# A change to a kernel

A Trainium2 kernel in Tile for eight cores. Each change is traced through the code before it is run; then its result is given, and at the end why.

## The inputs

From the reference program:

~~~python
kernel_name = 'mk_adj_resnorm_d1_adj_1024_871dae'
_drawn_inputs = setup_float32
def setup_float32(seed: int = 0):
    np.random.seed(seed)
    _w = jnp.asarray
    def _rec_inputs():
        import jax
        import jax.numpy as jnp
        _gk = jax.random.key(0)
        x = -0.0002928 + 1 * jax.random.normal(jax.random.fold_in(_gk, 1), (4096, 1024), jnp.float32)
        _a = jax.random.bernoulli(jax.random.fold_in(_gk, 2), 0.00195312, (4096, 4096))
        _af = _a.astype(jnp.float32)
        adj = _af
        return x, adj
    x, adj = _rec_inputs()
    def _L0_gnn_setup():
        import jax, jax.numpy as jnp
        import numpy as np
        N = 4096
        D_IN = 1024
        H = 16
        DH = D_IN // H
        ALPHA = 0.2
        MASK_VAL = -65500.0
        key = jax.random.key(0)
        ks = jax.random.split(key, 7)
        x = jax.random.normal(ks[0], (N, D_IN), dtype=jnp.float32)
        adj = jax.random.randint(ks[1], (N, N), 0, 2).astype(jnp.float32)
        s = 1.0 / np.sqrt(D_IN)
        W_seq = jax.random.normal(ks[2], (D_IN, D_IN), dtype=jnp.float32) * s
        a1 = jax.random.normal(ks[3], (DH,), dtype=jnp.float32) / np.sqrt(DH)
        a2 = jax.random.normal(ks[4], (DH,), dtype=jnp.float32) / np.sqrt(DH)
        W_out = jax.random.normal(ks[5], (D_IN, D_IN), dtype=jnp.float32) * s
        b_out = jax.random.normal(ks[6], (D_IN,), dtype=jnp.float32) * 0.01
        return {'x': x, 'adj': adj, 'W_seq': W_seq, 'a1': a1, 'a2': a2, 'W_out': W_out, 'b_out': b_out}
    _L0_gnn_all = _L0_gnn_setup()
    _L0_gnn_in = {k: v for k, v in _L0_gnn_all.items() if k in ('W_seq', 'a1', 'a2', 'W_out', 'b_out', )}
    del _L0_gnn_all
    return {
        "x": x,
        "adj": adj,
        "L0_gnn_W_seq": _L0_gnn_in["W_seq"],
        "L0_gnn_a1": _L0_gnn_in["a1"],
        "L0_gnn_a2": _L0_gnn_in["a2"],
        "L0_gnn_W_out": _L0_gnn_in["W_out"],
        "L0_gnn_b_out": _L0_gnn_in["b_out"],
    }
def setup_float32(seed=0):
    import zlib
    import numpy as np
    out = dict(_drawn_inputs(seed))
    spreads = {}
    factors = {'L0_gnn_b_out': 6.668}
    for name, (base, spread) in spreads.items():
        noise = np.random.default_rng([zlib.crc32(name.encode()), seed]).standard_normal(out[name].shape)
        drawn = base * np.exp(spread * noise) if base else spread * noise
        out[name] = jnp.asarray(drawn.astype(out[name].dtype))
    for name, factor in factors.items():
        out[name] = (out[name] * factor).astype(out[name].dtype)
    return out
def setup_inputs():
    return {k: jnp.asarray(v).astype(jnp.bfloat16) for k, v in setup_float32(0).items()}
~~~

## The kernel

This version passes the check below.

~~~python
from collections import deque
import concourse.bass as bass
from concourse import mybir
from concourse.masks import make_identity
from concourse.replica_groups import get_cc_xor_peer_info
ALU = mybir.AluOpType
ACTF = mybir.ActivationFunctionType
AX = mybir.AxisListType
BF = mybir.dt.bfloat16
F32 = mybir.dt.float32
F16 = mybir.dt.float16
U32 = mybir.dt.uint32
U16 = mybir.dt.uint16
N, D, H, DH = 4096, 1024, 16, 64
RT = 4
ET = 9
K = 32
F = D + 2 * H
ALPHA = 0.2
GROUPS = [list(range(8))]
def input_shard_spec():
    r = ("core_a", "core_b", "hbm")
    return {"x": (r, None), "adj": (r, None)}
def _rank0_route(arm):
    rank = arm.logical % 8
    peer = get_cc_xor_peer_info(arm.logical, rank, node_id_4=arm.node_id_4)
    route = dict(pid=peer.peer_pid, routing_id=peer.peer_routing_id, dma_engine_mask=peer.peer_dma_mask)
    return rank, route
def _arrivals_at_rank0():
    return [bin(get_cc_xor_peer_info(r, r, node_id_4=0).peer_dma_mask).count("1") for r in range(1, 8)]
def kernel(tc, ins, outs):
    nc = tc.nc
    x, adj = ins["x"], ins["adj"]
    w_seq, w_out = ins["L0_gnn_W_seq"], ins["L0_gnn_W_out"]
    a1, a2, b_out = ins["L0_gnn_a1"], ins["L0_gnn_a2"], ins["L0_gnn_b_out"]
    out = outs[0]
    table = nc.dram_tensor("seq_table", [8, 512, F], U16)
    table_rows = table[:, :, :].flatten().rearrange("(a b) -> a b", b=F)
    lands = [nc.dram_tensor(f"land{t}", [8, 128, D], BF) for t in range(RT)]
    on0 = nc.sync.partition_id() == 0
    ET_ = mybir.EngineType
    ordered = {ET_.PE, ET_.Activation, ET_.DVE, ET_.Pool}
    with (
        tc.sbuf_pool(name="const", bufs=1) as cp,
        tc.sbuf_pool(name="work", bufs=1) as wp,
        tc.psum_pool(name="big", bufs=3) as pb,
        tc.psum_pool(name="small", bufs=2) as ps,
        tc.manual_schedule(engines=ordered),
    ):
        nc.scalar.preload_act_table_set("natural_log_exp_and_others")
        xt = [cp.tile([128, D], BF, name=f"x{t}") for t in range(RT)]
        wseq = wp.tile([128, 8, D], BF, name="wseq", tag="b16", bufs=2)
        WT = wp.tile([128, 8, 8, 128], BF, name="WT", tag="b16", bufs=2)
        ad = [wp.tile([128, N], BF, name=f"ad{t}", tag="b8", bufs=10) for t in range(RT)]
        wv = w_seq[:, :].rearrange("(k p) n -> p k n", p=128)
        def load_x(t):
            nc.sync.dma_start(out=xt[t][:], in_=x[t * 128:(t + 1) * 128, :])
        def load_adj(t):
            nc.sync.dma_start(out=ad[t][:], in_=adj[t * 128:(t + 1) * 128, :])
        acol = cp.tile([128, 2], BF, name="acol")
        load_adj(0)
        load_x(0)
        for q in range(4):
            nc.sync.dma_start(out=wseq[:, 2 * q:2 * q + 2, :], in_=wv[:, 2 * q:2 * q + 2, :])
            if q == 0:
                for i, av in enumerate((a1, a2)):
                    for hh in range(2):
                        nc.sync.dma_start(out=acol[hh * DH:(hh + 1) * DH, i:i + 1], in_=av[:].unsqueeze(1))
        for t in range(1, RT):
            load_x(t)
        for t in range(1, RT):
            load_adj(t)
        bo = cp.tile([2, D], BF, name="bo")
        nc.vector.memset(bo[:], 1.0)
        nc.scalar.dma_start(out=bo[0:1, :], in_=b_out[:].unsqueeze(0))
        ident = cp.tile([128, 128], BF, name="ident")
        make_identity(nc, ident[:])
        ablk = cp.tile([128, 2, 2], BF, name="ablk")
        nc.vector.memset(ablk[:], 0.0)
        seg_iota = cp.tile([128, 256], BF, name="seg_iota")
        nc.gpsimd.iota(seg_iota[:], [[1, 256]], base=1, channel_multiplier=0, allow_small_or_imprecise_dtypes=True)
        seg_base = cp.tile([128, 16, 8], F32, name="seg_base")
        nc.gpsimd.iota(seg_base[:], [[256, 16], [0, 8]], base=0, channel_multiplier=0, allow_small_or_imprecise_dtypes=True)
        upper = cp.tile([128, 128], BF, name="upper")
        nc.gpsimd.memset(upper[:], 1.0)
        nc.gpsimd.affine_select(out=upper[:], in_=upper[:], compare_op=ALU.is_gt, fill=0.0, base=0, pattern=[[1, 128]], channel_multiplier=-1)
        iota_e = cp.tile([128, ET * 128], F16, name="iota_e")
        nc.gpsimd.iota(iota_e[:], [[1, ET * 128]], base=0, channel_multiplier=0, allow_small_or_imprecise_dtypes=True)
        iota_k = cp.tile([128, K], F32, name="iota_k")
        nc.gpsimd.iota(iota_k[:], [[1, K]], base=0, channel_multiplier=0, allow_small_or_imprecise_dtypes=True)
        epos = cp.tile([128, ET], F32, name="epos")
        nc.gpsimd.iota(epos[:], [[128, ET]], base=0, channel_multiplier=1, allow_small_or_imprecise_dtypes=True)
        ones_r = cp.tile([2, 128], BF, name="ones_r")
        nc.vector.memset(ones_r[:], 1.0)
        ones32 = cp.tile([32, 128], F32, name="ones32")
        nc.vector.memset(ones32[:], 1.0)
        identf = cp.tile([128, 128], F32, name="identf")
        nc.vector.tensor_copy(identf[:], ident[:])
        V = cp.tile([128, RT, K + 1 + H], F32, name="V")
        mine = cp.tile([128, RT, F], U16, name="mine")
        s2v = mine[:, :, D:F].bitcast(F32)
        s2own = cp.tile([128, RT, H], F32, name="s2own")
        s2all = cp.tile([128, 8, RT, H], F32, name="s2all")
        wa = cp.tile([128, 8, 2, 8, 2], BF, name="wa")
        wout = wp.tile([128, 8, D], BF, name="wout", tag="b16", bufs=2)
        xT = [None] * RT
        def x_transpose(t):
            pt = ps.tile([128, 8, 128], BF, name="sm")
            for k in range(8):
                nc.tensor.transpose(pt[:, k, :], xt[t][:, k * 128:(k + 1) * 128], ident[:])
            xT[t] = wp.tile([128, 8, 128], BF, name=f"xT{t}")
            nc.scalar.copy(xT[t][:], pt[:])
        def fold_scores(fill):
            pwa = ps.tile([128, 8, 8, 2, 2], F32, name="sm")
            for g in range(4):
                pt = pb.tile([128, 2, 8, 128], BF, name="mm")
                for kk in range(2):
                    for c in range(8):
                        nc.tensor.transpose(pt[:, kk, c, :], wseq[:, 2 * g + kk, c * 128:(c + 1) * 128], ident[:])
                nc.scalar.copy(WT[:, 2 * g, :, :], pt[:, 0, :, :])
                nc.scalar.copy(WT[:, 2 * g + 1, :, :], pt[:, 1, :, :])
                if g:
                    fold_mm(pwa, g - 1)
            project_seq(0)
            fold_mm(pwa, 3)
            fill(4)
            for q in range(2):
                nc.vector.tensor_copy(wa[:, :, q, :, :], pwa[:, :, :, q, :])
        def fold_mm(pwa, g):
            for k in (2 * g, 2 * g + 1):
                for c in range(8):
                    nc.tensor.matmul(pwa[:, k, c, :, :].rearrange("p a b -> p (a b)"), WT[:, k, c, :], ablk[:].rearrange("p a b -> p (a b)"), start=True, stop=True)
        def project_seq(t):
            sq = pb.tile([128, D], F32, name="mm")
            for k in range(8):
                for hf in range(2):
                    nc.tensor.matmul(sq[:, hf * 512:(hf + 1) * 512], xT[t][:, k, :], wseq[:, k, hf * 512:(hf + 1) * 512], start=(k == 0), stop=(k == 7))
            dst = mine[:, t, 0:D].bitcast(BF)
            nc.scalar.copy(dst.rearrange("p (d h) -> p h d", h=H), sq[:].rearrange("p (h d) -> p h d", h=H))
        def project_scores(t):
            sp = ps.tile([128, 2, H], F32, name="sm")
            for k in range(8):
                nc.tensor.matmul(sp[:].rearrange("p a b -> p (a b)"), xT[t][:, k, :], wa[:, k, :, :, :].rearrange("p q c b -> p (q c b)"), start=(k == 0), stop=(k == 7))
            nc.scalar.copy(s2v[:, t, :], sp[:, 1, :])
            nc.scalar.copy(s2own[:, t, :], sp[:, 1, :])
            nc.scalar.copy(V[:, t, K + 1:], sp[:, 0, :])
        st = [dict() for _ in range(RT)]
        s1e = [cp.tile([128, ET, H], F32, name=f"s1e{t}") for t in range(RT)]
        jidx = [cp.tile([128, ET], U32, name=f"ji{t}") for t in range(RT)]
        onehot = [cp.tile([128, ET, 128], BF, name=f"oh{t}") for t in range(RT)]
        def encode(t, eng, lo=0, hi=16):
            e3 = ad[t][:].rearrange("p (s c) -> p s c", s=16)[:, lo:hi, :]
            eng.tensor_tensor(e3, e3, seg_iota[:].unsqueeze(1).to_broadcast([128, hi - lo, 256]), ALU.mult)
        def segment(t, s):
            if s == 0:
                st[t]["sl"] = wp.tile([128, 16, 8], F32, name="sl", bufs=2)
            nc.vector.max(st[t]["sl"][:, s, :], ad[t][:, s * 256:(s + 1) * 256])
        def slots(t):
            sl = st[t]["sl"]
            mk = wp.tile([128, 16, 8], F32, name="mk", bufs=2)
            deg = wp.tile([128, 1], F32, name="deg", bufs=4)
            degb = wp.tile([128, 1], BF, name="degb", bufs=4)
            half = wp.tile([128, 1], F32, name="half", bufs=4)
            nc.vector.tensor_scalar(mk[:], sl[:], 0.0, None, ALU.is_gt)
            yield 1
            nc.vector.tensor_reduce(deg[:], mk[:].rearrange("p a b -> p (a b)"), AX.X, ALU.add)
            nc.vector.tensor_tensor(mk[:], mk[:], seg_base[:], ALU.mult)
            nc.vector.tensor_copy(degb[:], deg[:])
            nc.vector.tensor_tensor(sl[:], sl[:], mk[:], ALU.add)
            nc.vector.tensor_scalar(half[:], deg[:], 0.5, -0.5, ALU.mult, ALU.add)
            st[t].update(degb=degb, half=half)
            yield 1
            cur = sl[:].rearrange("p a b -> p (a b)")
            for r in range(K // 8):
                nc.vector.max(V[:, t, 8 * r:8 * r + 8], cur)
                yield 1
                if r < K // 8 - 1:
                    nx = wp.tile([128, 128], F32, name="nx", bufs=4)
                    nc.vector.match_replace(nx[:], V[:, t, 8 * r:8 * r + 8], cur, 0.0)
                    cur = nx[:]
                    yield 1
        def ranges(t):
            half = st[t]["half"]
            po = ps.tile([128, 512], F32, name="sm")
            nc.tensor.matmul(po[:, 0:1], upper[:], st[t]["degb"][:], start=True, stop=True)
            yield 1
            nmid = wp.tile([128, 1], F32, name="nmid", bufs=4)
            nc.vector.scalar_tensor_tensor(nmid[:], po[:, 0:1], -1.0, half[:], ALU.mult, ALU.subtract)
            nc.vector.tensor_copy(V[:, t, K:K + 1], po[:, 0:1])
            dist = wp.tile([128, ET * 128], F16, name="dist", bufs=2)
            nc.scalar.activation(dist[:], iota_e[:], ACTF.Abs, bias=nmid[:])
            vh = wp.tile([128, 2, K + 1 + H], BF, name="vh", bufs=2)
            yield 1
            nc.vector.tensor_copy(vh[:, 0, :], V[:, t, :])
            yield 1
            nc.vector.tensor_tensor(vh[:, 1, :], V[:, t, :], vh[:, 0, :], ALU.subtract)
            yield 3
            OT = wp.tile([128, ET, 128], BF, name="OT", bufs=2)
            nc.vector.tensor_scalar(OT[:].rearrange("p a b -> p (a b)"), dist[:], half[:], None, ALU.is_le)
            st[t].update(OT=OT, vh=vh)
        def spread(t):
            OT, vh = st[t]["OT"], st[t]["vh"]
            ev = ps.tile([128, ET, K + 1 + H], F32, name="sm")
            for e in range(ET):
                for q in range(2):
                    nc.tensor.matmul(ev[:, e, :], OT[:, e, :], vh[:, q, :], start=(q == 0), stop=(q == 1))
            pt = pb.tile([128, 2048], BF, name="mm")
            for e in range(ET):
                nc.tensor.transpose(pt[:, e * 128:(e + 1) * 128], OT[:, e, :], ident[:])
            nc.scalar.copy(s1e[t][:], ev[:, :, K + 1:])
            nc.scalar.copy(onehot[t][:].rearrange("p a b -> p (a b)"), pt[:, 0:ET * 128])
            st[t]["ev"] = ev
            yield 5
        def pick(t):
            ev = st[t]["ev"]
            ke = wp.tile([128, ET], F32, name="ke", bufs=2)
            nc.vector.tensor_tensor(ke[:], epos[:], ev[:, :, K], ALU.subtract)
            yield 1
            sel = wp.tile([128, ET, K], F32, name="sel", bufs=2)
            nc.vector.tensor_tensor(sel[:], iota_k[:].unsqueeze(1).to_broadcast([128, ET, K]), ke[:].unsqueeze(2).to_broadcast([128, ET, K]), ALU.is_equal)
            yield 1
            nc.vector.tensor_tensor(sel[:], sel[:], ev[:, :, 0:K], ALU.mult)
            yield 1
            jf = wp.tile([128, ET], F32, name="jf", bufs=2)
            nc.vector.tensor_reduce(jf[:], sel[:], AX.X, ALU.add)
            yield 1
            nc.vector.tensor_scalar(jidx[t][:], jf[:], 1.0, 0.0, ALU.subtract, ALU.max)
        mbc = cp.tile([128, 2 * H], F32, name="mbc")
        def score_range():
            mm2 = wp.tile([128, 2, H], F32, name="mm2")
            s2r = s2all[:].rearrange("p r t h -> p h (r t)")
            nc.vector.tensor_reduce(mm2[:, 1, :], s2r, AX.X, ALU.min)
            nc.vector.tensor_reduce(mm2[:, 0, :], s2r, AX.X, ALU.max)
            nc.vector.tensor_scalar(mm2[:, 1, :], mm2[:, 1, :], -1.0, None, ALU.mult)
            pm = ps.tile([32, 128], F32, name="sm")
            nc.tensor.transpose(pm[:], mm2[:].rearrange("p a b -> p (a b)"), identf[:])
            yield 3
            mx = wp.tile([32, 1], F32, name="mx")
            nc.vector.tensor_reduce(mx[:], pm[:], AX.X, ALU.max)
            yield 1
            dg = wp.tile([32, 32], F32, name="dg")
            nc.vector.tensor_scalar(dg[:], identf[0:32, 0:32], mx[:], None, ALU.mult)
            pm2 = ps.tile([128, 32], F32, name="sm")
            nc.tensor.matmul(pm2[:], ones32[:], dg[:], start=True, stop=True)
            yield 3
            nc.vector.tensor_copy(mbc[:], pm2[:])
        CH = 3
        def gathers(t):
            gs = []
            for c in range(ET // CH):
                G = wp.tile([128, CH, F], U16, name="G", tag="b8", bufs=10)
                for q in range(CH):
                    e = CH * c + q
                    nc.gpsimd.indirect_dma_start(G[:, q, :], None, table_rows, bass.IndirectOffsetOnAxis(ap=jidx[t][:, e:e + 1], axis=0), bounds_check=N - 1, oob_is_err=False)
                gs.append(G)
            st[t]["gs"] = gs
        def weigh(t, parts=1):
            u = wp.tile([128, ET, H], F32, name="u", bufs=2)
            lm = wp.tile([128, ET, H], F32, name="lm", bufs=2)
            w = wp.tile([128, ET, H], BF, name="w", bufs=3)
            st[t]["w"] = w
            nc.vector.tensor_tensor(lm[:], s1e[t][:], mbc[:, 0:H].unsqueeze(1).to_broadcast([128, ET, H]), ALU.add)
            nc.vector.scalar_tensor_tensor(lm[:], lm[:], ALPHA, lm[:], ALU.mult, ALU.max)
            for p in range(parts):
                for c in range(p * 3 // parts, (p + 1) * 3 // parts):
                    cs = slice(CH * c, CH * c + CH)
                    nc.vector.tensor_tensor(u[:, cs, :], st[t]["gs"][c][:, :, D:F].bitcast(F32), s1e[t][:, cs, :], ALU.add)
                ps_ = slice(p * ET // parts, (p + 1) * ET // parts)
                yield 1
                nc.vector.scalar_tensor_tensor(u[:, ps_, :], u[:, ps_, :], ALPHA, u[:, ps_, :], ALU.mult, ALU.max)
                yield 1
                nc.vector.tensor_tensor(u[:, ps_, :], u[:, ps_, :], lm[:, ps_, :], ALU.subtract)
                nc.scalar.activation(w[:, ps_, :], u[:, ps_, :], ACTF.Exp)
                yield 2
        on_pool = [(2, 7), (2, 8), (3, 6), (3, 7), (3, 8)]
        def pool_scale(t):
            for u, e in on_pool:
                if u == t:
                    gv = st[t]["gs"][e // CH][:, e % CH, 0:D].bitcast(BF).rearrange("p (d h) -> p d h", h=H)
                    nc.gpsimd.tensor_tensor(gv, gv, st[t]["w"][:, e, :].unsqueeze(1).to_broadcast([128, DH, H]), ALU.mult)
        def attend(t, e):
            if e == 0:
                st[t]["acc"] = pb.tile([128, D], F32, name="mm")
                st[t]["den"] = ps.tile([128, H], F32, name="sm")
            acc, den, w, G = st[t]["acc"], st[t]["den"], st[t]["w"], st[t]["gs"][e // CH]
            q = e % CH
            gv = G[:, q, 0:D].bitcast(BF).rearrange("p (d h) -> p d h", h=H)
            if (t, e) not in on_pool:
                nc.vector.tensor_tensor(gv, gv, w[:, e, :].unsqueeze(1).to_broadcast([128, DH, H]), ALU.mult)
            for hf in range(2):
                nc.tensor.matmul(acc[:, hf * 512:(hf + 1) * 512], onehot[t][:, e, :], G[:, q, hf * 512:(hf + 1) * 512].bitcast(BF), start=(e == 0), stop=(e == ET - 1))
            nc.tensor.matmul(den[:], onehot[t][:, e, :], w[:, e, :], start=(e == 0), stop=(e == ET - 1))
        def normalize(t):
            rd = wp.tile([128, H], F32, name="rd", bufs=2)
            nc.vector.tensor_scalar(rd[:], st[t]["den"][:], 1e-30, None, ALU.max)
            nc.vector.reciprocal(rd[:], rd[:])
            hid = wp.tile([128, D], BF, name="hid", bufs=2)
            nc.vector.tensor_tensor(hid[:].rearrange("p (h d) -> p d h", h=H), st[t]["acc"][:].rearrange("p (d h) -> p d h", h=H), rd[:].unsqueeze(1).to_broadcast([128, DH, H]), ALU.mult)
            pt = ps.tile([128, 8, 128], BF, name="sm")
            for k in range(8):
                nc.tensor.transpose(pt[:, k, :], hid[:, k * 128:(k + 1) * 128], ident[:])
            hT = wp.tile([128, 8, 128], BF, name="hT", bufs=2)
            nc.scalar.copy(hT[:], pt[:])
            st[t]["hT"] = hT
        def outproj(t, parts, between=lambda: None):
            hT = st[t]["hT"]
            neg = wp.tile([128, D], F32, name="neg")
            ex = wp.tile([128, D], BF, name="ex", bufs=2)
            n = D // parts
            pos = []
            for p in range(parts):
                po = pb.tile([128, n], F32, name="mm")
                pos.append(po)
                for k in range(8):
                    for q in range(0, n, 512):
                        nc.tensor.matmul(po[:, q:q + 512], hT[:, k, :], wout[:, k, p * n + q:p * n + q + 512], start=(k == 0), stop=False)
                for q in range(0, n, 512):
                    nc.tensor.matmul(po[:, q:q + 512], ones_r[:], bo[:, p * n + q:p * n + q + 512], start=False, stop=True)
                sl = slice(p * n, (p + 1) * n)
                nc.scalar.activation(neg[:, sl], po[:], ACTF.Relu, scale=-1.0, bias=1.0)
                between()
                nc.scalar.activation(ex[:, sl], neg[:, sl], ACTF.Exp, scale=-1.0)
            st[t].update(po=pos, ex=ex)
        def residual(t, parts=1):
            po, ex = st[t]["po"], st[t]["ex"]
            y = wp.tile([128, D], BF, name="y", bufs=2)
            sm = wp.tile([128, 6], F32, name="sm6", bufs=2)
            for p in range(parts):
                sl = slice(p * D // parts, (p + 1) * D // parts)
                nc.vector.tensor_tensor(y[:, sl], po[p][:], ex[:, sl], ALU.max)
                nc.vector.scalar_tensor_tensor(y[:, sl], y[:, sl], 1.0, xt[t][:, sl], ALU.mult, ALU.add, accum_out=sm[:, 4 + p:5 + p])
            if parts == 2:
                nc.vector.tensor_tensor(sm[:, 4:5], sm[:, 4:5], sm[:, 5:6], ALU.add)
            nc.vector.tensor_scalar(sm[:, 1:2], sm[:, 4:5], -1.0 / D, None, ALU.mult)
            nc.scalar.activation(ex[:], y[:], ACTF.Square, bias=sm[:, 1:2], accum_out=sm[:, 2:3])
            st[t].update(y=y, sm=sm)
        def variance(t):
            sm = st[t]["sm"]
            nc.vector.tensor_scalar(sm[:, 2:3], sm[:, 2:3], 1.0 / D, 1e-5, ALU.mult, ALU.add)
            nc.scalar.activation(sm[:, 2:3], sm[:, 2:3], ACTF.Ln)
            nc.scalar.activation(sm[:, 3:4], sm[:, 2:3], ACTF.Exp, scale=-0.5)
        def scale(t):
            y, sm = st[t]["y"], st[t]["sm"]
            o = wp.tile([128, D], BF, name="o", bufs=3)
            nc.vector.tensor_scalar(o[:], y[:], sm[:, 1:2], sm[:, 3:4], ALU.add, ALU.mult)
            st[t]["o"] = o
        with tc.collective(replica_groups=GROUPS, shared_outs=[table[:, :, :], s2all[:]], sems=RT + 1) as cc:
            def send(t):
                return cc.remote_dma_broadcast_einops(table[:, t * 128:(t + 1) * 128, :], mine[:, t, :], remote_sem=cc.sems[t], repeat="R p f -> S R p f")
            fillers = deque()
            def fill(n):
                for _ in range(n):
                    if fillers:
                        fillers.popleft()()
            def run(*stages):
                for stage in stages:
                    for n in stage:
                        fill(n)
            def merge(*stages):
                live = list(stages)
                while live:
                    for stage in list(live):
                        n = next(stage, None)
                        if n is None:
                            live.remove(stage)
                        else:
                            yield n - 1
            def queue_tile(t, enc):
                if enc:
                    for lo in range(8 if t == 3 else 0, 16, 4):
                        fillers.append(lambda lo=lo: encode(t, nc.vector, lo, lo + 4))
                for q in range(16):
                    fillers.append(lambda q=q: segment(t, q))
            def project(t):
                project_seq(t)
                project_scores(t)
            x_transpose(0)
            queue_tile(0, True)
            fill(4)
            for hh in range(2):
                nc.vector.tensor_copy(ablk[hh * DH:(hh + 1) * DH, :, hh], acol[hh * DH:(hh + 1) * DH, :])
            fill(99)
            run(slots(0))
            queue_tile(1, True)
            fold_scores(fill)
            project_scores(0)
            inc = send(0)
            encode(3, nc.gpsimd, 0, 8)
            for t in range(1, RT):
                x_transpose(t)
            project(1)
            send(1)
            project(2)
            send(2)
            project(3)
            inc2 = cc.remote_dma_broadcast_einops(s2all[:].rearrange("p r t h -> p r (t h)"), s2own[:].rearrange("p t h -> p (t h)"), remote_sem=cc.sems[RT], repeat="R p f -> S p R f")
            send(3)
            fill(99)
            queue_tile(2, True)
            run(slots(1))
            fill(99)
            queue_tile(3, True)
            run(slots(2), merge(ranges(0), ranges(1)), spread(0), merge(pick(0), spread(1)))
            cc.wait_inc(cc.sems[RT], inc2, acquire=[s2all[:]])
            fill(99)
            rng = score_range()
            fillers.extend([lambda: next(rng, None)] * 4)
            run(merge(pick(1), slots(3)))
            fill(99)
            for t in range(RT):
                cc.wait_inc(cc.sems[t], inc, acquire=[table[:, t * 128:(t + 1) * 128, :]])
        arrivals = _arrivals_at_rank0()
        out_v = out[:, :].rearrange("(r t p) f -> t r p f", t=RT, p=128)
        gathers(0)
        gathers(1)
        nc.gpsimd.dma_start(out=wout[:], in_=w_out[:, :].rearrange("(k p) n -> p k n", p=128))
        with tc.collective(replica_groups=GROUPS, shared_outs=[l[:, :, :] for l in lands], sems=RT + 6) as cc:
            def ship(t):
                o = st[t]["o"]
                for arm in tc.SwitchCoreId([mybir.EngineType.Pool], n=128):
                    rank, route = _rank0_route(arm)
                    if rank:
                        cc.remote_dma(lands[t][rank, :, :], o[:], remote_sem=cc.sems[t + rank - 1 if t == RT - 1 else t], **route)
                    elif t == 0:
                        cc.wait_entry_barrier(synchronizes=[lands[t][:, :, :]])
                nc.sync.dma_start(out=out_v[t][0], in_=o[:], cond=on0, cond_hint=True)
            def store(t):
                if t < RT - 1:
                    for arm in tc.SwitchCoreId([mybir.EngineType.Pool], n=128):
                        if arm.logical % 8 == 0:
                            cc.wait_inc(cc.sems[t], sum(arrivals), acquire=[lands[t][:, :, :]])
                    nc.sync.dma_start(out=out_v[t][1:8], in_=lands[t][1:8, :, :], cond=on0, cond_hint=True)
                else:
                    for r in range(1, 8):
                        for arm in tc.SwitchCoreId([mybir.EngineType.Pool], n=128):
                            if arm.logical % 8 == 0:
                                cc.wait_inc(cc.sems[t + r - 1], arrivals[r - 1], acquire=[lands[t][r, :, :]])
                        nc.sync.dma_start(out=out_v[t][r], in_=lands[t][r, :, :], cond=on0, cond_hint=True)
            attends = deque(lambda e=e: attend(0, e) for e in range(ET))
            first = weigh(0, 3)
            fillers.extend(([lambda: next(first, None)] * 3 + [lambda: attends.popleft()()] * 3) * 3)
            run(merge(ranges(2), ranges(3)), spread(2), pick(2), spread(3), pick(3))
            fill(99)
            gathers(2)
            gathers(3)
            run(weigh(1))
            for e in range(2):
                attend(1, e)
            normalize(0)
            for e in range(2, ET):
                attend(1, e)
            run(weigh(2))
            pool_scale(2)
            outproj(0, 1)
            for t in range(1, RT + 1):
                def edges(lo, hi):
                    if t + 1 < RT:
                        for e in range(lo, hi):
                            attend(t + 1, e)
                edges(0, 1)
                if t > 1:
                    variance(t - 2)
                edges(1, 2)
                if t == RT - 1:
                    outproj(t - 1, 1, lambda: normalize(t))
                elif t < RT:
                    normalize(t)
                edges(2, 3)
                if t > 1:
                    scale(t - 2)
                    ship(t - 2)
                edges(3, 6)
                if t + 2 < RT:
                    run(weigh(t + 2))
                    pool_scale(t + 2)
                edges(6, 9)
                if t > 1:
                    store(t - 2)
                residual(t - 1, 2 if t == RT else 1)
                if t < RT and t != RT - 2:
                    outproj(t, 2 if t == RT - 1 else 1)
            variance(RT - 1)
            scale(RT - 1)
            ship(RT - 1)
            store(RT - 1)
~~~

## The check

Each version is built for the chip and then run in the instruction-level simulator with its race detector on. The run must end, and the outputs must be finite and agree with the reference within bounds. A version can fail by a data race, a semaphore race, a deadlock, NaN or inf, wrong values, a read of memory that it has not written, or a refusal by the build. The simulator fills memory that was never written with NaN and refuses most reads of bytes that still belong to an earlier tile. Tile gives a tile its slot at its first write; tiles of one tag take their slots in the order in which the code first writes them, while other ready work may be reordered; a deadlock over slots is found when the kernel is built.

## Change 1, to the kernel above

~~~diff
--- before.py
+++ after.py
@@ -17,6 +17,11 @@
 K = 32
 F = D + 2 * H
 ALPHA = 0.2
+MASK = 65500.0
+ZS = 2
+ZR = 8 * ZS
+ZF = D + H + 16
+SPREAD = 40.0
 GROUPS = [list(range(8))]
 def input_shard_spec():
     r = ("core_a", "core_b", "hbm")
@@ -37,7 +42,13 @@
     table = nc.dram_tensor("seq_table", [8, 512, F], U16)
     table_rows = table[:, :, :].flatten().rearrange("(a b) -> a b", b=F)
     lands = [nc.dram_tensor(f"land{t}", [8, 128, D], BF) for t in range(RT)]
-    on0 = nc.sync.partition_id() == 0
+    zpart = nc.dram_tensor("zero_partials", [8, ZR, ZF], BF)
+    s2h = nc.dram_tensor("score2_by_head", [H, N], F32)
+    s1d = nc.dram_tensor("score1_by_tile", [RT, 128, H], F32)
+    fin = nc.dram_tensor("dense_rows", [RT, 128, D], BF)
+    landf = nc.dram_tensor("dense_all", [8, RT, 128, D], BF)
+    rank = nc.sync.partition_id()
+    on0 = rank == 0
     ET_ = mybir.EngineType
     ordered = {ET_.PE, ET_.Activation, ET_.DVE, ET_.Pool}
     with (
@@ -79,7 +90,7 @@
         nc.vector.memset(ablk[:], 0.0)
         seg_iota = cp.tile([128, 256], BF, name="seg_iota")
         nc.gpsimd.iota(seg_iota[:], [[1, 256]], base=1, channel_multiplier=0, allow_small_or_imprecise_dtypes=True)
-        seg_base = cp.tile([128, 16, 8], F32, name="seg_base")
+        seg_base = cp.tile([128, 16, 8], BF, name="seg_base")
         nc.gpsimd.iota(seg_base[:], [[256, 16], [0, 8]], base=0, channel_multiplier=0, allow_small_or_imprecise_dtypes=True)
         upper = cp.tile([128, 128], BF, name="upper")
         nc.gpsimd.memset(upper[:], 1.0)
@@ -96,6 +107,20 @@
         nc.vector.memset(ones32[:], 1.0)
         identf = cp.tile([128, 128], F32, name="identf")
         nc.vector.tensor_copy(identf[:], ident[:])
+        ones_f = cp.tile([128, 128], F32, name="ones_f")
+        nc.gpsimd.memset(ones_f[:], 1.0)
+        ones_b = cp.tile([128, 128], BF, name="ones_b")
+        nc.gpsimd.memset(ones_b[:], 1.0)
+        minus = cp.tile([128, ZR], BF, name="minus")
+        nc.gpsimd.memset(minus[:], -1.0)
+        degs = cp.tile([128, RT], F32, name="degs")
+        esum = cp.tile([128, 2], F32, name="esum")
+        zfb = cp.tile([128, RT + 1], BF, name="zfb")
+        nc.gpsimd.memset(zfb[:], 0.0)
+        zone = cp.tile([128, RT, ZS], F32, name="zone")
+        zbad = cp.tile([128, 1], F32, name="zbad")
+        s1zone = cp.tile([128, ZS * H], F32, name="s1zone")
+        s1zall = cp.tile([128, 8, ZS * H], F32, name="s1zall")
         V = cp.tile([128, RT, K + 1 + H], F32, name="V")
         mine = cp.tile([128, RT, F], U16, name="mine")
         s2v = mine[:, :, D:F].bitcast(F32)
@@ -153,24 +178,25 @@
             eng.tensor_tensor(e3, e3, seg_iota[:].unsqueeze(1).to_broadcast([128, hi - lo, 256]), ALU.mult)
         def segment(t, s):
             if s == 0:
-                st[t]["sl"] = wp.tile([128, 16, 8], F32, name="sl", bufs=2)
+                st[t]["sl"] = wp.tile([128, 16, 8], BF, name="sl", bufs=RT)
             nc.vector.max(st[t]["sl"][:, s, :], ad[t][:, s * 256:(s + 1) * 256])
         def slots(t):
             sl = st[t]["sl"]
-            mk = wp.tile([128, 16, 8], F32, name="mk", bufs=2)
-            deg = wp.tile([128, 1], F32, name="deg", bufs=4)
+            mk = wp.tile([128, 16, 8], BF, name="mk", bufs=2)
+            slg = wp.tile([128, 16, 8], F32, name="slg", bufs=2)
+            deg = degs[:, t:t + 1]
             degb = wp.tile([128, 1], BF, name="degb", bufs=4)
             half = wp.tile([128, 1], F32, name="half", bufs=4)
             nc.vector.tensor_scalar(mk[:], sl[:], 0.0, None, ALU.is_gt)
             yield 1
-            nc.vector.tensor_reduce(deg[:], mk[:].rearrange("p a b -> p (a b)"), AX.X, ALU.add)
+            nc.vector.tensor_reduce(deg, mk[:].rearrange("p a b -> p (a b)"), AX.X, ALU.add)
             nc.vector.tensor_tensor(mk[:], mk[:], seg_base[:], ALU.mult)
-            nc.vector.tensor_copy(degb[:], deg[:])
-            nc.vector.tensor_tensor(sl[:], sl[:], mk[:], ALU.add)
-            nc.vector.tensor_scalar(half[:], deg[:], 0.5, -0.5, ALU.mult, ALU.add)
+            nc.vector.tensor_copy(degb[:], deg)
+            nc.vector.tensor_tensor(slg[:], sl[:], mk[:], ALU.add)
+            nc.vector.tensor_scalar(half[:], deg, 0.5, -0.5, ALU.mult, ALU.add)
             st[t].update(degb=degb, half=half)
             yield 1
-            cur = sl[:].rearrange("p a b -> p (a b)")
+            cur = slg[:].rearrange("p a b -> p (a b)")
             for r in range(K // 8):
                 nc.vector.max(V[:, t, 8 * r:8 * r + 8], cur)
                 yield 1
@@ -244,6 +270,117 @@
             nc.tensor.matmul(pm2[:], ones32[:], dg[:], start=True, stop=True)
             yield 3
             nc.vector.tensor_copy(mbc[:], pm2[:])
+        zb = wp.tile([128, 8 * D], BF, name="zb", tag="b16", bufs=2)
+        zoff = [0]
+        def carve(parts, n, dt=BF):
+            m = n * (2 if dt == F32 else 1)
+            a = zb[0:parts, zoff[0]:zoff[0] + m]
+            zoff[0] += m
+            return a.bitcast(F32) if dt == F32 else a
+        def by_head(ap):
+            return ap.rearrange("p (s h) -> p s h", h=H)
+        zsb, zr = carve(ZR, ZF), carve(ZR, ZF)
+        zoneT = carve(ZR, RT * 128).rearrange("p (t i) -> p t i", t=RT)
+        zwide = carve(128, RT * ZR).rearrange("p (t s r) -> p t s r", t=RT, s=ZS)
+        W = [carve(128, ZR * H) for t in range(RT)]
+        def enc_sums():
+            for hf in range(2):
+                c = slice(2048 * (1 - hf), 2048 * (2 - hf))
+                nc.scalar.activation(zb[:, 0:2048], ad[3][:, c], ACTF.Copy, accum_out=esum[:, hf:hf + 1])
+        def zero_rows():
+            zr1 = wp.tile([128, RT, ZS, H], F32, name="zr1")
+            nc.vector.tensor_scalar(zfb[:, 0:3], degs[:, 0:3], 0.0, None, ALU.is_equal)
+            nc.vector.tensor_tensor(esum[:, 0:1], esum[:, 0:1], esum[:, 1:2], ALU.add)
+            yield 1
+            nc.vector.tensor_scalar(zfb[:, 3:4], esum[:, 0:1], 0.0, None, ALU.is_equal)
+            pz = pb.tile([128, 512], F32, name="mm")
+            nc.tensor.matmul(pz[:, 0:RT + 1], upper[:], zfb[:], start=True, stop=False)
+            for k in range(1, RT + 1):
+                nc.tensor.matmul(pz[:, k:RT + 1], ones_b[:], zfb[:, 0:RT + 1 - k], start=False, stop=(k == RT))
+            yield 3
+            for s in range(ZS):
+                nc.vector.scalar_tensor_tensor(zone[:, :, s], pz[:, 0:RT], float(s), zfb[:, 0:RT], ALU.is_equal, ALU.mult)
+            nc.vector.tensor_scalar(zbad[:], pz[:, RT:RT + 1], float(ZS), None, ALU.is_gt)
+            yield 1
+            for s in range(ZS):
+                nc.vector.tensor_tensor(zr1[:, :, s, :], V[:, :, K + 1:], zone[:, :, s:s + 1].to_broadcast([128, RT, H]), ALU.mult)
+            pz = pb.tile([128, 512], F32, name="mm")
+            for t in range(RT):
+                nc.tensor.matmul(pz[:, 0:ZS * H], ones_f[:], zr1[:, t, :, :].rearrange("p s h -> p (s h)"), start=(t == 0), stop=(t == RT - 1))
+            yield 3
+            nc.vector.tensor_copy(s1zone[:], pz[:, 0:ZS * H])
+        def check_edges():
+            st[0]["chk"] = chk = pb.tile([ZR, 512], F32, name="mm")
+            for t in range(RT):
+                for c in range(8):
+                    nc.tensor.matmul(chk[:], ones_b[:, 0:ZR], ad[t][:, c * 512:(c + 1) * 512], start=(t == 0 and c == 0), stop=False)
+            for t in range(RT):
+                nc.tensor.matmul(chk[:, 0:128], minus[:], st[t]["sl"][:].rearrange("p a b -> p (a b)"), start=False, stop=False)
+        def check_counts():
+            over = wp.tile([128, 3, RT], F32, name="over")
+            ovb = wp.tile([128, RT], BF, name="ovb")
+            nc.vector.tensor_tensor(over[:, 0, :], degs[:], V[:, :, K], ALU.add)
+            nc.vector.tensor_scalar(over[:, 1, :], degs[:], float(K), zbad[:], ALU.is_gt, ALU.add)
+            yield 1
+            nc.vector.tensor_scalar(over[:, 0, :], over[:, 0, :], float(ET * 128), None, ALU.is_gt)
+            yield 1
+            nc.vector.tensor_tensor(ovb[:], over[:, 0, :], over[:, 1, :], ALU.add)
+            chk = st[0]["chk"]
+            nc.tensor.matmul(chk[:, 0:RT], ones_b[:, 0:ZR], ovb[:], start=False, stop=True)
+            missed = carve(ZR, 1, F32)
+            junk = carve(ZR, 512)
+            nc.scalar.activation(junk, chk[:], ACTF.Copy, accum_out=missed)
+            rng = carve(ZR, H, F32)
+            nc.vector.tensor_tensor(rng, mbc[0:ZR, 0:H], mbc[0:ZR, H:2 * H], ALU.add)
+            yield 1
+            wide = carve(ZR, 1, F32)
+            nc.vector.tensor_reduce(wide, rng, AX.X, ALU.max)
+            yield 1
+            nc.vector.tensor_scalar(wide, wide, SPREAD, None, ALU.is_gt)
+            yield 1
+            nc.vector.tensor_tensor(zsb[:, D + H:D + H + 1], wide, missed, ALU.add)
+        def zero_partials():
+            zm = carve(128, ZR * H, F32)
+            nc.vector.tensor_tensor(by_head(zm), by_head(s1zall[:].rearrange("p r f -> p (r f)")), mbc[:, 0:H].unsqueeze(1).to_broadcast([128, ZR, H]), ALU.add)
+            am = carve(128, RT * H, F32)
+            nc.vector.tensor_tensor(by_head(am), s2own[:], mbc[:, 0:H].unsqueeze(1).to_broadcast([128, RT, H]), ALU.subtract)
+            A, C = carve(128, RT * H), carve(128, RT * H)
+            nc.scalar.activation(A, am, ACTF.Exp)
+            nc.scalar.activation(C, am, ACTF.Exp, scale=ALPHA)
+            ba, ea = carve(128, ZR * H, F32), carve(128, ZR * H, F32)
+            nc.vector.tensor_scalar(ba, zm, 1.0 - ALPHA, 0.0, ALU.mult, ALU.min)
+            nc.vector.tensor_scalar(ea, zm, ALPHA - 1.0, 0.0, ALU.mult, ALU.min)
+            B, E = carve(128, ZR * H), carve(128, ZR * H)
+            nc.scalar.activation(B, ba, ACTF.Exp)
+            nc.scalar.activation(E, ea, ACTF.Exp)
+            yield 2
+            ce = [carve(128, ZR * H) for _ in range(2)]
+            for t in range(RT):
+                for q, (o, a, b) in enumerate(((W[t], A, B), (ce[t % 2], C, E))):
+                    nc.vector.tensor_tensor(by_head(o), by_head(b), a[:, t * H:(t + 1) * H].unsqueeze(1).to_broadcast([128, ZR, H]), ALU.mult)
+                yield 1
+                nc.vector.tensor_tensor(W[t], W[t], ce[t % 2], ALU.max)
+            yield 1
+            pn = pb.tile([ZR, H, DH], F32, name="mm")
+            for h in range(H):
+                for t in range(RT):
+                    nc.tensor.matmul(pn[:, h, :], by_head(W[t])[:, :, h], mine[:, t, 0:D].bitcast(BF).rearrange("p (d h) -> p d h", h=H)[:, :, h], start=(t == 0), stop=(t == RT - 1))
+            pd = ps.tile([ZR, ZR, H], F32, name="sm")
+            for t in range(RT):
+                nc.tensor.matmul(pd[:].rearrange("p s h -> p (s h)"), ones_b[:, 0:ZR], W[t], start=(t == 0), stop=(t == RT - 1))
+            nc.scalar.copy(zsb[:, 0:D].rearrange("p (d h) -> p h d", h=H), pn[:])
+            yield 3
+            dz = carve(ZR, ZR * H, F32)
+            nc.vector.tensor_tensor(by_head(dz), pd[:], identf[0:ZR, 0:ZR].unsqueeze(2).to_broadcast([ZR, ZR, H]), ALU.mult)
+            yield 1
+            with nc.allow_low_precision("denominator partials are summed in float32 and rounded once"):
+                nc.vector.tensor_reduce(zsb[:, D:D + H], dz.rearrange("p (s h) -> p h s", h=H), AX.X, ALU.add)
+        def zero_map():
+            nc.vector.tensor_copy(zwide, zone[:].unsqueeze(3).to_broadcast([128, RT, ZS, 8]))
+            pt = ps.tile([ZR, RT, 128], BF, name="sm")
+            for t in range(RT):
+                nc.tensor.transpose(pt[:, t, :], zwide[:, t, :, :].rearrange("p s r -> p (s r)"), ident[:])
+            nc.scalar.copy(zoneT, pt[:])
         CH = 3
         def gathers(t):
             gs = []
@@ -288,21 +425,31 @@
             if (t, e) not in on_pool:
                 nc.vector.tensor_tensor(gv, gv, w[:, e, :].unsqueeze(1).to_broadcast([128, DH, H]), ALU.mult)
             for hf in range(2):
-                nc.tensor.matmul(acc[:, hf * 512:(hf + 1) * 512], onehot[t][:, e, :], G[:, q, hf * 512:(hf + 1) * 512].bitcast(BF), start=(e == 0), stop=(e == ET - 1))
-            nc.tensor.matmul(den[:], onehot[t][:, e, :], w[:, e, :], start=(e == 0), stop=(e == ET - 1))
+                nc.tensor.matmul(acc[:, hf * 512:(hf + 1) * 512], onehot[t][:, e, :], G[:, q, hf * 512:(hf + 1) * 512].bitcast(BF), start=(e == 0), stop=False)
+            nc.tensor.matmul(den[:], onehot[t][:, e, :], w[:, e, :], start=(e == 0), stop=False)
+        def add_zero_rows(t):
+            acc, den = st[t]["acc"], st[t]["den"]
+            for hf in range(2):
+                nc.tensor.matmul(acc[:, hf * 512:(hf + 1) * 512], zoneT[:, t, :], zr[:, hf * 512:(hf + 1) * 512], start=False, stop=True)
+            nc.tensor.matmul(den[:], zoneT[:, t, :], zr[:, D:D + H], start=False, stop=True)
         def normalize(t):
+            add_zero_rows(t)
             rd = wp.tile([128, H], F32, name="rd", bufs=2)
             nc.vector.tensor_scalar(rd[:], st[t]["den"][:], 1e-30, None, ALU.max)
             nc.vector.reciprocal(rd[:], rd[:])
             hid = wp.tile([128, D], BF, name="hid", bufs=2)
             nc.vector.tensor_tensor(hid[:].rearrange("p (h d) -> p d h", h=H), st[t]["acc"][:].rearrange("p (d h) -> p d h", h=H), rd[:].unsqueeze(1).to_broadcast([128, DH, H]), ALU.mult)
+            st[t]["hid"] = hid
+            hidden_T(t)
+        def hidden_T(t):
+            hid = st[t]["hid"]
             pt = ps.tile([128, 8, 128], BF, name="sm")
             for k in range(8):
                 nc.tensor.transpose(pt[:, k, :], hid[:, k * 128:(k + 1) * 128], ident[:])
             hT = wp.tile([128, 8, 128], BF, name="hT", bufs=2)
             nc.scalar.copy(hT[:], pt[:])
             st[t]["hT"] = hT
-        def outproj(t, parts, between=lambda: None):
+        def outproj(t, parts, between=lambda: None, wout=wout):
             hT = st[t]["hT"]
             neg = wp.tile([128, D], F32, name="neg")
             ex = wp.tile([128, D], BF, name="ex", bufs=2)
@@ -344,7 +491,17 @@
             o = wp.tile([128, D], BF, name="o", bufs=3)
             nc.vector.tensor_scalar(o[:], y[:], sm[:, 1:2], sm[:, 3:4], ALU.add, ALU.mult)
             st[t]["o"] = o
-        with tc.collective(replica_groups=GROUPS, shared_outs=[table[:, :, :], s2all[:]], sems=RT + 1) as cc:
+        def dense(buf, hid, xf):
+            wo = buf[:].rearrange("p (k n) -> p k n", k=8)
+            nc.sync.dma_start(out=wo, in_=w_out[:, :].rearrange("(k p) n -> p k n", p=128))
+            st[RT:] = [dict(hid=hid)]
+            xt[RT:] = [xf]
+            hidden_T(RT)
+            outproj(RT, 1, wout=wo)
+            residual(RT)
+            variance(RT)
+            scale(RT)
+        with tc.collective(replica_groups=GROUPS, shared_outs=[table[:, :, :], s2all[:], s1zall[:]], sems=RT + 2) as cc:
             def send(t):
                 return cc.remote_dma_broadcast_einops(table[:, t * 128:(t + 1) * 128, :], mine[:, t, :], remote_sem=cc.sems[t], repeat="R p f -> S R p f")
             fillers = deque()
@@ -400,7 +557,10 @@
             run(slots(1))
             fill(99)
             queue_tile(3, True)
-            run(slots(2), merge(ranges(0), ranges(1)), spread(0), merge(pick(0), spread(1)))
+            enc_sums()
+            run(slots(2), merge(ranges(0), ranges(1), zero_rows()), spread(0), merge(pick(0), spread(1)))
+            inc3 = cc.remote_dma_broadcast_einops(s1zall[:], s1zone[:], remote_sem=cc.sems[RT + 1], repeat="R p f -> S p R f")
+            check_edges()
             cc.wait_inc(cc.sems[RT], inc2, acquire=[s2all[:]])
             fill(99)
             rng = score_range()
@@ -409,12 +569,13 @@
             fill(99)
             for t in range(RT):
                 cc.wait_inc(cc.sems[t], inc, acquire=[table[:, t * 128:(t + 1) * 128, :]])
+            cc.wait_inc(cc.sems[RT + 1], inc3, acquire=[s1zall[:]])
         arrivals = _arrivals_at_rank0()
         out_v = out[:, :].rearrange("(r t p) f -> t r p f", t=RT, p=128)
         gathers(0)
         gathers(1)
         nc.gpsimd.dma_start(out=wout[:], in_=w_out[:, :].rearrange("(k p) n -> p k n", p=128))
-        with tc.collective(replica_groups=GROUPS, shared_outs=[l[:, :, :] for l in lands], sems=RT + 6) as cc:
+        with tc.collective(replica_groups=GROUPS, shared_outs=[l[:, :, :] for l in lands] + [zpart[:, :, :]], sems=RT + 7) as cc:
             def ship(t):
                 o = st[t]["o"]
                 for arm in tc.SwitchCoreId([mybir.EngineType.Pool], n=128):
@@ -439,7 +600,12 @@
             attends = deque(lambda e=e: attend(0, e) for e in range(ET))
             first = weigh(0, 3)
             fillers.extend(([lambda: next(first, None)] * 3 + [lambda: attends.popleft()()] * 3) * 3)
-            run(merge(ranges(2), ranges(3)), spread(2), pick(2), spread(3), pick(3))
+            run(merge(ranges(2), ranges(3), check_counts()), spread(2), pick(2), zero_partials(), spread(3), pick(3))
+            zero_map()
+            incz = cc.remote_dma_broadcast_einops(zpart[:, :, :], zsb, remote_sem=cc.sems[RT + 6], repeat="R p f -> S R p f")
+            cc.wait_inc(cc.sems[RT + 6], incz, acquire=[zpart[:, :, :]])
+            for s in range(ZS):
+                nc.sync.dma_start(out=zr[s * 8:(s + 1) * 8, :], in_=zpart[:, bass.ds(rank * ZS + s, 1), :].squeeze(1))
             fill(99)
             gathers(2)
             gathers(3)
@@ -483,3 +649,65 @@
             scale(RT - 1)
             ship(RT - 1)
             store(RT - 1)
+        pf = pb.tile([1, 512], F32, name="mm")
+        nc.tensor.matmul(pf[:, 0:1], zr[:, D + H:D + H + 1], ones_b[0:ZR, 0:1], start=True, stop=True)
+        flag = cp.tile([1, 1], U32, name="flag")
+        nc.vector.tensor_scalar(flag[:], pf[0:1, 0:1], 0.0, None, ALU.is_gt)
+        rv = nc.values_load(flag[0:1, 0:1], min_val=0, max_val=1)
+        with tc.If(rv > 0):
+            bufA = wp.tile([128, 8 * D], BF, name="bufA", tag="b16", bufs=2)
+            bufB = wp.tile([128, 8 * D], BF, name="bufB", tag="b16", bufs=2)
+            rows = [wp.tile([128, RT, D], BF, name=f"rows{r}", tag="b8", bufs=10) for r in range(8)]
+            am1 = wp.tile([128, N], BF, name="am1", tag="b8", bufs=10)
+            prob = wp.tile([128, N], BF, name="prob", tag="b8", bufs=10)
+            for r in range(8):
+                nc.sync.dma_start(out=rows[r][:].bitcast(U16), in_=table[r, :, 0:D].rearrange("(t p) f -> p t f", p=128))
+            nc.sync.dma_start(out=s1d[:, :, :].rearrange("t p h -> p t h"), in_=V[:, :, K + 1:])
+            s2T = bufB[0:H, :].bitcast(F32)
+            for c in range(4):
+                pt = pb.tile([H, 8, 128], F32, name="mm")
+                for q in range(8):
+                    nc.tensor.transpose(pt[:, q, :], s2all[:, 2 * c + q // RT, q % RT, :], identf[:])
+                nc.scalar.copy(s2T[:, c * 1024:(c + 1) * 1024], pt[:].rearrange("p a b -> p (a b)"))
+            nc.sync.dma_start(out=s2h[:, :], in_=s2T)
+            s2b, sc = bufA[:].bitcast(F32), bufB[:].bitcast(F32)
+            s1c = wp.tile([128, H], F32, name="s1c")
+            stat = wp.tile([128, 3], F32, name="stat")
+            hidf = wp.tile([128, D], BF, name="hid", bufs=2)
+            xf = wp.tile([128, D], BF, name="ex", bufs=2)
+            with tc.For_i(0, RT, 1) as i:
+                nc.sync.dma_start(out=am1[:], in_=adj[bass.ds(i * 128, 128), :])
+                nc.sync.dma_start(out=xf[:], in_=x[bass.ds(i * 128, 128), :])
+                nc.sync.dma_start(out=s1c[:], in_=s1d[bass.ds(i, 1), :, :].squeeze(0))
+                nc.vector.tensor_scalar(am1[:], am1[:], 1.0, None, ALU.subtract)
+                for h in range(H):
+                    nc.sync.dma_start(out=s2b, in_=s2h[h:h + 1, :].to_broadcast([128, N]))
+                    nc.vector.tensor_scalar(sc, s2b, s1c[:, h:h + 1], None, ALU.add)
+                    nc.vector.scalar_tensor_tensor(sc, sc, ALPHA, sc, ALU.mult, ALU.max)
+                    nc.vector.scalar_tensor_tensor(sc, am1[:], MASK, sc, ALU.mult, ALU.add)
+                    nc.vector.tensor_reduce(stat[:, 0:1], sc, AX.X, ALU.max)
+                    nc.vector.tensor_scalar(stat[:, 0:1], stat[:, 0:1], -1.0, None, ALU.mult)
+                    nc.scalar.activation(prob[:], sc, ACTF.Exp, bias=stat[:, 0:1], accum_out=stat[:, 1:2])
+                    nc.vector.reciprocal(stat[:, 2:3], stat[:, 1:2])
+                    acc = pb.tile([128, 512], F32, name="mm")
+                    for c in range(4):
+                        pt = ps.tile([128, 8, 128], BF, name="sm")
+                        for q in range(8):
+                            j = 8 * c + q
+                            nc.tensor.transpose(pt[:, q, :], prob[:, j * 128:(j + 1) * 128], ident[:])
+                        pT = wp.tile([128, 8, 128], BF, name="hT", bufs=2)
+                        nc.scalar.copy(pT[:], pt[:])
+                        for q in range(8):
+                            j = 8 * c + q
+                            nc.tensor.matmul(acc[:, 0:DH], pT[:, q, :], rows[j // RT][:, j % RT, :].rearrange("p (d h) -> p d h", h=H)[:, :, h], start=(j == 0), stop=(j == 31))
+                    nc.vector.tensor_scalar(hidf[:, h * DH:(h + 1) * DH], acc[:, 0:DH], stat[:, 2:3], None, ALU.mult)
+                dense(bufA, hidf, xf)
+                nc.sync.dma_start(out=fin[bass.ds(i, 1), :, :].squeeze(0), in_=st[RT]["o"][:])
+            done = bufB[:, 0:RT * D].rearrange("p (t f) -> p t f", t=RT)
+            nc.sync.dma_start(out=done, in_=fin[:, :, :].rearrange("t p f -> p t f"))
+            with tc.collective(replica_groups=GROUPS, shared_outs=[landf[:, :, :, :]], sems=1) as cc:
+                for t in range(RT):
+                    inc = cc.remote_dma_broadcast_einops(landf[:, t, :, :], done[:, t, :], remote_sem=cc.sems[0], repeat="R p f -> S R p f")
+                cc.wait_inc(cc.sems[0], RT * inc, acquire=[landf[:, :, :, :]])
+            for t in range(RT):
+                nc.sync.dma_start(out=out_v[t], in_=landf[:, t, :, :])
~~~

### Trace

1. Hunks in order.
   - Constants ZS=2, ZR=16, ZF=1056 and five DRAM tensors; `rank` is named.
   - `seg_base` becomes BF. New constants: `ones_f`, `ones_b`, `minus`, `degs`, `esum`, `zfb`, `zone`, `zbad`, `s1zone`, `s1zall`.
   - `sl` and `mk` become BF, with `sl` at bufs=4; the sum moves to `slg`; `deg` becomes a column of `degs`.
   - `zb` (tag b16) is carved up. New stages are `enc_sums`, `zero_rows`, `check_edges`, `check_counts`, `zero_partials` and `zero_map`, using PSUM tags mm and sm.
   - `attend` leaves its groups open; `add_zero_rows` closes them. `hidden_T` is split out; `outproj` takes `wout`; `dense` is added.
   - Collective 1 gets RT+2 semaphores and `s1zall`; collective 2 gets RT+7 and `zpart`.
   - `check_counts` joins a merge with `ranges(2)` and `ranges(3)`; a fallback under `tc.If` follows.

2. Does BF in `sl`, `mk` and `seg_base` lose values? Encoded columns are 1 to 256, and bases are multiples of 256 up to 3840 = 15*256. All are exact in bf16, and `slg`, where they are added, is F32. Nothing is lost.

3. Tag b16 has two slots. First writes in code order are `wseq`, `WT`, `zb` (in `enc_sums`), `wout` (the DMA after `gathers(1)`), then `bufB` and `bufA`. `WT` is last read in `fold_mm` and `wseq` in `project_seq(3)`, both before `enc_sums`. `zb` and `wout` get those slots without a cycle.

4. Does the carving fit 8192 columns? `zsb` and `zr` reach 2112, `zoneT` 2624, `zwide` 2688, four `W` 3712. `missed`, `junk`, `rng`, `wide` reach 4260. `zm` 4772, `am` 4900, `A`, `C` 5028, `ba`, `ea` 6052, `B`, `E` 6564, `ce` 7076, `dz` 7588. It fits, and every F32 offset is even in BF elements, so it is 4-byte aligned.

5. `zsb` has columns 1041 to 1055 that no stage writes, yet the broadcast sends all 1056. Are those bytes unwritten? `enc_sums` writes `zb[:, 0:2048]`, which covers `zsb` at 0 to 1055. They hold finite adjacency values.

6. `check_edges` needs `st[3]["sl"]` filled. `queue_tile(3, True)` queues 2 encodes and 16 segments, 18 fillers. `slots(2)` fills 9, the merge of two `ranges` and `zero_rows` fills 2+2+4 = 8, and `spread(0)` fills 5: 22 in all. All 18 have been issued before `check_edges`. `enc_sums` reads `ad[3]` partly unencoded, but only a test against zero uses that sum.

7. `zero_rows`, middle trip k=2: `pz[:, 2:5]` gains the sums of `zfb[:, 0:3]`. With all trips, column c holds the zero rows of earlier tiles plus the prefix from `upper`, and column 4 the total. `degs[:, 0:3]` come from slots(0) to (2), already issued; column 3 uses `esum`. `V[:, :, K + 1:]` was written by the four `project_scores`. The inputs exist.

8. PSUM slots. `chk` holds one of three mm slots from `check_edges` until the `junk` activation; `acc` of tile 0 holds a second; the `pt` of `spread(2)`, then `pn`, rotate in the rest. For sm, `den` holds one, and `ev(2)`, `pd`, `ev(3)` follow each other, each released by DVE or ACT work issued before the next. No cycle appears.

9. `check_counts` runs in `merge(ranges(2), ranges(3), check_counts())`. Its first lines are `nc.vector.tensor_tensor(over[:, 0, :], degs[:], V[:, :, K], ALU.add)` and the `over[:, 1, :]` compare, then `yield 1`. Who writes `V[:, :, 32]` for t = 0 to 3? `slots` writes columns 0 to 31 and `project_scores` writes 33 to 48. Column 32 is written only by `nc.vector.tensor_copy(V[:, t, K:K + 1], po[:, 0:1])` in `ranges`. No memset touches `V`.

10. The merge by hand. Round 1: `next` on `ranges(2)` issues the `po` matmul and stops at its first `yield 1`, ahead of the copy into `V`. `ranges(3)` does the same. `check_counts` then issues the `over` add over all four tiles. Round 2: `ranges(2)` issues `nmid` and the copy into `V[:, 2, 32]`, and `ranges(3)` the one into `V[:, 3, 32]`. Tiles 0 and 1 were written in collective 1; tiles 2 and 3 were not.

11. Could scheduling put the copies first? DVE is in `ordered`, so the code's order stands, and dependency tracking sees a read before a write, hence makes the copy wait for the read. Could a filler have written the column? Each merge yield in round 1 is n-1 = 0, so none runs, and the queued fillers are `weigh` and `attend`, which do not write `V`. On each core the add reads 128x2 F32 words that nothing has written.

12. What the NaN does next: `over[:, 0, 2:4]` becomes NaN, and `is_gt` against 1152 probably turns it into 0, so `ovb` and the flag may remain finite. The fault is then the read itself, more than a bad output.

13. Remaining places. `zpart` row `rank*2+s` matches the (r s) order of `s1zall`, and `zr` rows (s r) match `zoneT`. `zr` is loaded after the wait on `sems[RT + 6]`, and `normalize(0)` comes later. The flag sums the same column from all ranks, and all 16 rows of a rank's `zsb` hold one value there (`chk` and `mbc` have equal rows), so cores agree on the branch. `pn` is 4096 bytes, two banks, with 64-column outputs that never straddle a bank. The Trainium skill's PSUM page says a `first_mm` clears bits over the whole bank and leaves data; each head's four matmuls finish before the next head starts, so the groups in `pn` do not disturb each other.

14. Weighing: the carving, slots, indices and groups close. The read of `V[:, 2:4, K]` ahead of its only writers holds on every core and schedule. The forecast is a failure by a read of never-written memory; the related alternative is that it gets reported as NaN on the way, with a small chance that the compare swallows it unnoticed.

Verdict before the run: it reads memory that it has not written, or goes out of bounds (chance of passing: 6 in 100).

### Result

The version read memory that it had not written, or went out of bounds.

~~~text
concourse.bass_interp.WorkerFailure: Worker process crashed during simulation: 1 (exit code 1), 3 (exit code 1), 5 (exit code 1), 6 (exit code 1), 7 (exit code 1), 8 (exit code 1)
Worker 1 raised RuntimeError: Attempt to read data for sbuf tensor V_181 (id: 39) accessed memory that's partially uninitialized
(The other workers' errors are in this exception's `raised`, and on stderr.)
~~~

## Trying a fix

Steps 9 to 11 found this. The message's partially uninitialized `V_181` fits the read of `V[:, :, K]` in `check_counts`, where columns for tiles 2 and 3 lack their writers. The add must follow both `ranges` copies; one leading yield supplies that and keeps the merge.

~~~diff
--- before.py
+++ after.py
@@ -320,4 +320,5 @@
             over = wp.tile([128, 3, RT], F32, name="over")
             ovb = wp.tile([128, RT], BF, name="ovb")
+            yield 1
             nc.vector.tensor_tensor(over[:, 0, :], degs[:], V[:, :, K], ALU.add)
             nc.vector.tensor_scalar(over[:, 1, :], degs[:], float(K), zbad[:], ALU.is_gt, ALU.add)
~~~

In round 2 both `ranges` stages issue their copies before `check_counts` issues its add, so all four columns exist. The new yield adds no filler, since the merge passes on n - 1 = 0. The closing matmul of `chk` moves to round 4, behind the first `attend`; `chk` and `acc` take two of three mm slots, so no cycle is expected. The larger risk is a second fault in the untested zero-row path. Chance of passing: 77 in 100.

The patched version passed the check.

The run confirms that with the leading `yield 1` the reads find written bytes and the version passes; it was not run on a chip. The patch cures the fault, keeps the guard and the merge, and adds no filler. It gives up one merge round: the closing `chk` matmul is issued after the first `attend`. The pass does not show whether the branch under `tc.If` ran, so that hunk is not proven.

## Why change 1 failed

The rule comes from the check: most reads of bytes that were never written are refused, this add's among them, and in `ordered` engines the code's order decides what has been written.

Before the change each tile's column 32 was read only inside its own `ranges`, by the `vh` copies that follow the write.

A chip would be harmed too, by the code's order (not run): the overflow guard would test leftover bytes, so the `tc.If` choice would rest partly on garbage.

The trace in hindsight. The forecast was right, by the real cause. Step 10 decided it, and steps 9 and 11 hold with it.

Recounted: 9 + 8 + 5 = 22 fills up to the end of `spread(0)`, and 4 more from `merge(pick(0), spread(1))`, make 26 before `check_edges` against 18 queued; the carving ends at 7588 of 8192.

Step 12 guessed how the compare treats NaN; the run stopped at the read and never tested it. In step 14 the result was the refused read, not the alternative of a NaN being reported. The pass of the patched version agrees with the closings of steps 3 to 8 and 13, in the simulator only.

To carry over. When a reader of all tiles is merged with generators that write some of them, run the first round by hand: a write placed after a generator's first `yield` has not been issued when the next stage starts.
